# A change to a kernel

A Trainium2 kernel in raw Bass. Each change is traced through the code before it is run; then its result is given, and at the end why.

## The inputs

From the reference program:

~~~python
kernel_name = 'mk_conv_preact_d4_conv_nhwc128_r2_d8515e'
~~~

The reference program's inputs, by name, type and shape:

~~~text
x: float32 [1, 256, 256, 64]
L0_conv_Wa1: float32 [64, 16]
L0_conv_ba1: float32 [16]
L0_conv_Wa2: float32 [64, 16]
L0_conv_ba2: float32 [16]
L0_conv_Wb1: float32 [64, 16]
L0_conv_bb1: float32 [16]
L0_conv_Wb2: float32 [64, 16]
L0_conv_bb2: float32 [16]
L0_conv_ln2_g: float32 [16]
L0_conv_ln2_b: float32 [16]
L0_conv_Wg: float32 [64, 64]
L0_conv_bg: float32 [64]
L0_conv_Wz: float32 [16, 64]
L0_conv_bz: float32 [64]
L1_conv_mask: float32 [1, 256, 256]
L1_conv_pi_w: float32 [64, 64]
L1_conv_gi_w: float32 [64, 64]
L1_conv_pi_b: float32 [64]
L1_conv_gi_b: float32 [64]
L1_conv_po_w: float32 [64, 32]
L1_conv_go_w: float32 [64, 32]
L1_conv_po_b: float32 [64]
L1_conv_go_b: float32 [64]
L1_conv_ni_w: float32 [64]
L1_conv_ni_b: float32 [64]
L1_conv_no_w: float32 [32]
L1_conv_no_b: float32 [32]
L2_conv_norm_in_w: float32 [64]
L2_conv_norm_in_b: float32 [64]
L2_conv_g_in_w: float32 [128, 64]
L2_conv_p_in_w: float32 [128, 64]
L2_conv_g_out_w: float32 [64, 64]
L2_conv_norm_out_w: float32 [64]
L2_conv_norm_out_b: float32 [64]
L2_conv_p_out_w: float32 [64, 64]
L3_conv_src_mask: float32 [1, 256]
L3_conv_norm_scale: float32 [64]
L3_conv_norm_bias: float32 [64]
L3_conv_W_left: float32 [64, 64]
L3_conv_b_left: float32 [64]
L3_conv_W_right: float32 [64, 64]
L3_conv_b_right: float32 [64]
L3_conv_W_lgate: float32 [64, 64]
L3_conv_b_lgate: float32 [64]
L3_conv_W_rgate: float32 [64, 64]
L3_conv_b_rgate: float32 [64]
L3_conv_W_ogate: float32 [64, 64]
L3_conv_b_ogate: float32 [64]
L3_conv_out_norm_scale: float32 [64]
L3_conv_out_norm_bias: float32 [64]
L3_conv_W_out: float32 [64, 64]
L3_conv_b_out: float32 [64]
~~~

## The kernel

This version passes the check below. Parts that the changes do not touch are left out, as marked.

~~~python
from contextlib import ExitStack
import numpy as np
import concourse.bass as bass
# ... lines 4 to 10 stand in the diff
P = 128
N = 256
C = 64
HALF = N * N // 2
T = 512
NT = HALF // T
# ... lines 17 to 24 stand in the diff
def constants():
    k = np.zeros((P, K_ALL), np.float32)
    row = np.arange(P)
    k[:, K_ID:K_ID + P] = np.eye(P)
    for at, n in ((K_C64, 64), (K_C32, 32), (K_C16, 16)):
# ... lines 30 to 35 stand in the diff
        for j in range(JP if nq == 1 else tiles):
            for part in range(3):
                for q in range(nq):
                    for h in range(2):
                        col = K_SEL + (at + j) * P + q * 2 * cz + h * cz
                        if nq == 1:
# ... lines 42 to 46 left out
def known(eng, value):
    return value if isinstance(value, int) else eng.snap(value)
def at_least(eng, sem, value):
    if not isinstance(value, int) or value > 0:
        eng.wait_ge(sem, value)
class Steps:
    def __init__(self, sem):
        self.sem, self.n = sem, 0
    def done(self, instruction):
        instruction.then_inc(self.sem, 1)
        self.n += 1
    def wait(self, eng):
        at_least(eng, self.sem, self.n)
# ... lines 60 to 63 left out
WEIGHTS = RAW + ["zc"]
SLOT = {name: n for n, name in enumerate(WEIGHTS)}
# ... lines 66 to 79 left out
BIAS = {name: n for n, (name, _, _) in enumerate(FOLDED)}
PROJECTIONS = {1: ["gi", "pi"], 2: ["g2", "p2"], 3: ["g3", "p3"]}
OUTPUT_GATE = {2: "go2", 3: "go3"}
STACKED = ["g2", "p2", "g3", "p3"]
class Core:
    def __init__(self, nc, ctx, ins, out):
        self.nc, self.ins, self.out = nc, ins, out
        self.spent = []
        def sb(name, shape, dt=F32):
            return ctx.enter_context(nc.sbuf_tensor(name, shape, dt))
        self.xT = sb("xT", [P, HALF])
        self.w = sb("w", [P, len(WEIGHTS), P])
# ... lines 92 to 108 stand in the diff
        self.gate_d = nc.dram_tensor("gate_rows", (P, PITCH), F32).ap()
        self.rstd_d = nc.dram_tensor("rstd_parts", (3, 2 * HALF), BF16).ap()
    def area(self, shape, at, dt=F32):
        n = int(np.prod(shape))
        words = n if dt == F32 else (n + 1) // 2
        ap = self.work[:, at:at + words]
        if dt != F32:
            ap = ap.bitcast(dt)
        if len(shape) == 2:
            ap = ap.rearrange("p (a b) -> p a b", a=shape[0])
        if len(shape) == 3:
            ap = ap.rearrange("p (a b c) -> p a b c", a=shape[0], b=shape[1])
        assert at + words <= self.work.shape[1], (shape, at)
        return ap, at + words
    def sems(self, phase, names):
        if not self.spent or self.spent[-1][0] != phase:
            if len(self.spent) >= 2:
                for s in self.spent[-2][1]:
                    self.nc.gpsimd.sem_clear(s)
            if len(self.spent) >= 3:
                for s in self.spent[-3][1]:
                    self.nc.release_semaphore(s)
            self.spent.append((phase, []))
        found = [self.nc.alloc_semaphore(f"{phase}_{n}") for n in names.split()]
        self.spent[-1][1].extend(found)
        return found
# ... lines 135 to 150 left out
        for name, raw, at in (("g2", "g_in_w", 0), ("p2", "p_in_w", 0), ("go2", "g_out_w", h * C),
                              ("pout", "p_out_w", h * C)):
            put(name, h * C, at, ins[f"L2_conv_{raw}"].T)
        for name, raw, at in (("g3", "lgate", 0), ("g3", "rgate", C), ("p3", "left", 0), ("p3", "right", C),
                              ("go3", "ogate", h * C), ("wout", "out", h * C)):
            put(name, h * C, at, ins[f"L3_conv_W_{raw}"])
    return w
def vector_layout(ins):
# ... lines 159 to 163 left out
    layer = {**dict.fromkeys(VECTORS[1:5], "L0"), **dict.fromkeys(VECTORS[5:13], "L1"),
             **dict.fromkeys(VECTORS[13:17], "L2"), **dict.fromkeys(VECTORS[17:], "L3")}
    for name, l in layer.items():
        sides = {"b_gates": ("b_lgate", "b_rgate"), "b_values": ("b_left", "b_right")}.get(name, (name,))
        raw = np.concatenate([ins[f"{l}_conv_{side}"] for side in sides])
        v[:, VEC[name]] = np.tile(raw, P // raw.shape[0])
    return v
def load_weights(core):
    nc, ins, bank = core.nc, core.ins, core.bank
    consts, at = core.area([K_ALL], 0)
    zc_t, at = core.area([P], at)
    w = lambda name: core.w[:, SLOT[name], :]
    col = lambda name: core.vec[:, VEC[name]:VEC[name] + 1]
    def columns(names, first=0, last=None):
        at = SLOT[names[0]]
        return core.w[:, at + first:at + (last or len(names)), :].rearrange("p n m -> p (n m)")
    cuts = [(n, a, min(a + 4, len(f[0]))) for n, f in enumerate(FOLDS) for a in range(0, len(f[0]), 4)]
    with ExitStack() as ctx:
        landed, placed, zc_made, bias_mm, bias_sb, turned, scaled, centred, kept = core.sems(
# ... lines 183 to 185 left out
        def _(sp):
            sp.dma_start(core.w[:, 0:len(RAW), :], ins["weights"]).then_inc(landed, 16)
            sp.dma_start(core.vec[:, :], ins["vectors"]).then_inc(landed, 16)
        @block.tensor
        def _(pe):
            pe.wait_ge(landed, 48)
            for n, (name, _, shift) in enumerate(FOLDED):
                rows = slice(0, C if name in STACKED else P)
                mm = pe.matmul(bank[0][:, n:n + 1], w(name)[rows, :], col(shift)[rows, :], start=True, stop=True)
            mm.then_inc(bias_mm, 1)
            pe.wait_ge(zc_made, 1)
            pe.transpose(bank[1][:, 0:P], zc_t, consts[:, K_ID:K_ID + P]).then_inc(turned, 1)
            for n, (f, first, last) in enumerate(cuts):
# ... lines 199 to 201 left out
                pe.matmul(bank[2 + n % 4][:, 0:(last - first) * P], consts[:, centre:centre + P],
                          columns(names, first, last), start=True, stop=True).then_inc(centred, 1)
        @block.vector
        def _(dve):
            dve.wait_ge(landed, 48)
            dve.tensor_scalar(zc_t, consts[:, K_C64:K_C64 + P], col("out_norm_scale"), None,
                              ALU.mult).then_inc(zc_made, 1)
            dve.wait_ge(bias_mm, 1)
            for names, _, scale, _, _ in FOLDS:
                dve.tensor_scalar(columns(names), columns(names), col(scale), None, ALU.mult).then_inc(scaled, 1)
            for n, (name, b, _) in enumerate(FOLDED):
                if b:
                    ins_ = dve.tensor_tensor(core.bias[:, n:n + 1], bank[0][:, n:n + 1], col(b), ALU.add)
                else:
                    ins_ = dve.tensor_copy(core.bias[:, n:n + 1], bank[0][:, n:n + 1])
                ins_.then_inc(bias_sb, 1)
            dve.wait_ge(turned, 1)
            dve.tensor_copy(w("zc"), bank[1][:, 0:P]).then_inc(placed, 1)
            dve.tensor_copy(core.sel[:, :, :].rearrange("p a b -> p (a b)"), consts[:, K_SEL:K_ALL]).then_inc(placed, 1)
        @block.scalar
        def _(act):
# ... lines 223 to 229 stand in the diff
                nc.scalar.copy(columns(FOLDS[f][0], first, last), bank[2 + n % 4][:, 0:(last - first) * P]
                               ).then_inc(kept, 1)
def enter(core):
    nc, bank = core.nc, core.bank
    KC = 8
    x = core.ins["x"].rearrange("a (h p) (n k) c -> (a n) p h k c", h=2, k=KC)
    loads = N // KC
    xin, at = core.area([4, 2 * KC * C], 0)
    xpix, at = core.area([4, KC * 2 * C], at)
    xT = core.xT[:, :].rearrange("q (p k) -> q p k", k=N)
    with ExitStack() as ctx:
        paired_v, paired_a, turned, kept, counted = core.sems("enter", "paired_v paired_a turned kept counted")
        landed = core.sems("enter", "in0 in1 in2 in3")
# ... lines 243 to 249 left out
        def pairs(i, b):
            return (paired_v, paired_a)[b % 2], 2 * i + b // 2 + 1
        def pair(eng, copy, i, b):
            eng.wait_ge(landed[b], 32 * i + 32)
            at_least(eng, turned, 8 * i + 2 * b - 6)
            copy(xpix[:, b, :].rearrange("p (k h c) -> p h k c", k=KC, h=2),
                 xin[:, b, :].rearrange("p (h k c) -> p h k c", k=KC, h=2)).then_inc(pairs(i, b)[0], 1)
# ... lines 257 to 261 left out
        def _(sp):
            def load(i, b):
                n_at = known(sp, 4 * i + b)
                if not isinstance(i, int):
                    sem, value = pairs(i, b)
# ... lines 267 to 273 left out
        def _(pe):
            def turn(i, b):
                sem, value = pairs(i, b)
                pe.wait_ge(sem, value)
                for half in range(2):
                    at_least(pe, kept, 8 * i + 2 * b + half - 7)
                    for k in range(4):
                        at = (4 * half + k) * P
                        mm = pe.transpose(bank[2 * b + half][:, k * P:(k + 1) * P], xpix[:, b, at:at + P],
# ... lines 283 to 317 left out
def fold_group_norm(core, layer):
    nc, bank = core.nc, core.bank
    f = core.fold
    mean_var, gmean, dev, spread, gvar, r, b = (f[:, 0:2], f[:, 2:3], f[:, 3:4], f[:, 4:5], f[:, 5:6], f[:, 6:7], f[:, 7:8])
    b12, bg, ub = f[:, 8:9], f[:, 9:10], f[:, 10:11]
    w = lambda name: core.w[:, SLOT[name], :]
    with ExitStack() as ctx:
        dve_s, pe_s, pow_s = core.sems(f"fold{layer}", "dve pe pow")
        block = ctx.enter_context(nc.Block())
        @block.vector
        def _(dve):
            step = Steps(dve_s)
# ... lines 330 to 332 left out
            step.wait(dve)
            step.done(dve.tensor_tensor(dev, mean_var[:, 0:1], gmean, ALU.subtract))
            step.wait(dve)
            step.done(dve.scalar_tensor_tensor(out=spread, in0=dev, scalar=dev, in1=mean_var[:, 1:2],
                                               op0=ALU.mult, op1=ALU.add))
            dve.wait_ge(pe_s, 2)
            step.done(dve.tensor_scalar(gvar, bank[1][:, 0:1], core.cols[:, 0:1], None, ALU.add))
            dve.wait_ge(pow_s, 1)
            step.done(dve.scalar_tensor_tensor(out=b, in0=gmean, scalar=-1.0, in1=r, op0=ALU.mult, op1=ALU.mult))
            if layer == 0:
                dve.wait_ge(pe_s, 4)
                step.done(dve.tensor_scalar(w("w12"), w("w12"), r, None, ALU.mult))
                step.done(dve.tensor_scalar(w("wg"), w("wg"), r, None, ALU.mult))
                step.done(dve.tensor_tensor(b12, bank[2][:, 0:1], core.vec[:, VEC["b12"]:VEC["b12"] + 1], ALU.add))
                step.done(dve.tensor_tensor(bg, bank[3][:, 0:1], core.vec[:, VEC["bg"]:VEC["bg"] + 1], ALU.add))
            else:
# ... lines 349 to 363 stand in the diff
            pool.wait_ge(dve_s, 5)
            pool.tensor_tensor(r, gvar, core.cols[:, 2:3], ALU.pow).then_inc(pow_s, 1)
        @block.tensor
        def _(pe):
            pe.wait_ge(dve_s, 1)
            pe.matmul(bank[0][:, 0:1], core.grp[:, :], mean_var[:, 0:1], start=True, stop=True).then_inc(pe_s, 1)
# ... lines 370 to 378 left out
def project0(core, b12):
    nc, bank, xT = core.nc, core.bank, core.xT
    first, at = core.area([4, T], 0)
    prod, at = core.area([4, T], at)
    hid, at = core.area([4, T], at)
    wst = core.w[:, SLOT["w12"], :]
    dst = core.hid_d[0:64, 0:HALF].rearrange("q (n s t) -> n q s t", s=8, t=T)
# ... lines 386 to 391 left out
    with ExitStack() as ctx:
        mm, one, two, act_s = core.sems("proj0", "mm one two act")
        stored = core.sems("proj0", "st0 st1 st2 st3")
        block = ctx.enter_context(nc.Block())
        @block.tensor
        def _(pe):
            def pair(p, b):
                for k in range(2):
                    t = 2 * p + k
                    at_least(pe, two, t - 3)
                    pe.matmul(bank[2 * (b % 2) + k][:, :], wst, xT[:, ds(t * T, T)], start=True,
                              stop=True).then_inc(mm, 1)
            each_pair(pe.Fori, pair)
        @block.scalar
        def _(act):
            def factors(p, b):
                for k in range(2):
                    t, f = 2 * p + k, 2 * (b % 2) + k
                    act.wait_ge(mm, t + 1)
                    at_least(act, two, t - 3)
                    nc.scalar.activation(first[0:64, f, :], bank[f][0:64, :], ACT.Identity,
                                         bias=b12[0:64, :]).then_inc(one, 1)
            def sigmoid(p, b):
                act.wait_ge(two, 2 * p + 2)
                at_least(act, stored[b], 8 * (p - b))
                nc.scalar.activation(hid[:, b, :], prod[:, b, :], ACT.Sigmoid).then_inc(act_s, 1)
            def pair(p, b):
                factors(p, b)
                if not (isinstance(p, int) and p == 0):
                    sigmoid(p - 1, (b - 1) % 4)
# ... lines 422 to 424 left out
        def _(dve):
            def pair(p, b):
                for k in range(2):
                    f = 2 * (b % 2) + k
                    dve.wait_ge(one, 2 * p + k + 1)
                    at_least(dve, act_s, p - 3)
                    dve.scalar_tensor_tensor(out=prod[64 * k:64 * k + 64, b, :], in0=bank[f][64:128, :],
                                             scalar=b12[64:128, :], in1=first[0:64, f, :], op0=ALU.add,
                                             op1=ALU.mult).then_inc(two, 1)
            each_pair(dve.Fori, pair)
        @block.sync
        def _(sp):
            with sp.Fori(0, NT // 8) as i:
                for b in range(4):
                    i_at = known(sp, i)
                    sp.wait_ge(act_s, 4 * i + b + 1)
                    for k in range(2):
                        sp.dma_start(dst[ds(i_at, 1), :, 2 * b + k, :].rearrange("a q t -> q (a t)"),
# ... lines 443 to 680 stand in the diff
        landed, rep, made = core.sems(f"mask{layer}", "landed rep made")
        block = ctx.enter_context(nc.Block())
        if layer == 1:
            @block.sync
            def _(sp):
                sp.dma_start(mask, core.ins["L1_conv_mask"].rearrange("a (h p) k -> p (a h) k", h=2)).then_inc(landed, 16)
            @block.tensor
            def _(pe):
                pe.wait_ge(landed, 16)
                for kk in range(2):
                    for r in range(2):
                        mm = pe.transpose(core.bank[0][:, kk * N + r * P:kk * N + r * P + P],
                                          mask[:, r, kk * P:kk * P + P], core.ident[:, :])
                mm.then_inc(rep, 1)
            @block.vector
            def _(dve):
                dve.wait_ge(rep, 1)
                dve.tensor_copy(mask_t, core.bank[0][:, :]).then_inc(made, 1)
                dve.wait_ge(made, 1)
            return
        m = core.ins["L3_conv_src_mask"]
        m2, at = core.area([P], 6000)
        m1, at = core.area([N], at)
        ones, at = core.area([P], at)
# ... lines 705 to 710 left out
        def _(pe):
            pe.wait_ge(landed, 32)
            pe.transpose(core.bank[0][:, 0:2], m2[0:2, :], core.ident[0:2, 0:2]).then_inc(rep, 1)
            pe.wait_ge(made, 1)
            pe.matmul(core.bank[1][:, 0:N], ones[0:1, :], m1[0:1, :], start=True, stop=True).then_inc(rep, 1)
        @block.vector
        def _(dve):
            dve.memset(ones[0:1, :], 1.0).then_inc(made, 1)
            dve.wait_ge(rep, 1)
            dve.tensor_copy(mcol, core.bank[0][:, 0:2]).then_inc(made, 1)
            dve.wait_ge(rep, 2)
            dve.wait_ge(made, 2)
            dve.tensor_tensor(msq, mcol, mcol, ALU.mult).then_inc(made, 1)
# ... lines 724 to 726 left out
def mix(core, layer, part, channels, rows, offsets, turns, z_row, cz, mask, mask_t, sums):
    nc, bank = core.nc, core.bank
    s1, s2 = sums
    shift, msq = core.fold[:, 11:12], core.fold[:, 8:10]
    at = 4 * 2 * N
    ab, at = core.area([8, 2 * N], at)
    tt, at = core.area([4, 2 * N], at)
    zs, at = core.area([2, 2 * N], at)
    sq, at = core.area([2, 2 * N], at)
    src = [r.rearrange("(h m) (p k) -> m p h k", h=2, k=N) for r in rows]
# ... lines 737 to 739 left out
    TB = [[bank[0], bank[1]], [bank[2], bank[3]]]
    ZB = [bank[4], bank[5]]
    with ExitStack() as ctx:
        (masked_a, masked_b, turn_mm, ta_sb, tb_sb, z_mm, z_sb, sq_sb, s1_sb, s2_sb, begun, shifted) = core.sems(
            f"mix{layer}{part}", "masked_a masked_b turn_mm ta_sb tb_sb z_mm z_sb sq_sb s1_sb s2_sb begun shifted")
        landed = core.sems(f"mix{layer}{part}", "in0 in1 in2 in3")
        stored = core.sems(f"mix{layer}{part}", "st0 st1")
# ... lines 747 to 756 left out
        def exists(c):
            return not isinstance(c, int) or 0 <= c < channels
# ... lines 759 to 902 left out
    at = 4 * 2 * N
    root, at = core.area([2 * N], at)
    var, at = core.area([2 * N], at)
    rec, at = core.area([2 * N], at)
    parts, at = core.area([3, 2 * N], at, BF16)
    eps = core.cols[:, 1:2] if layer == 3 else core.cols[:, 0:1]
    flat_mask = mask.rearrange("p h k -> p (h k)")
    with ExitStack() as ctx:
        dve_s, ready, rooted, split, stored = core.sems(f"var{layer}", "dve ready rooted split stored")
# ... lines 912 to 947 left out
def finish(core, layer, nq, bg):
    nc, bank, xT = core.nc, core.bank, core.xT
    cz = C // nq
    J = SETS[nq]
    sets = NT // nq
    groups = sets // J
    out_w = {0: [f"wz{q}" for q in range(4)], 1: ["po0", "po1"], 2: ["pout"], 3: ["wout"]}[layer]
    stored_gate = layer >= 2
    FAC, GB, OB = [bank[0], bank[1]], [bank[2], bank[3]], bank[4:8]
    z, at = core.area([2, J, T], 0)
    gate, at = core.area([2, J, T] if stored_gate else [4, T], at)
    parts, at = core.area([2, T], at, BF16)
    zn, at = core.area([2, T], at)
    TERMS = 2 if stored_gate else 4
    term, at = core.area([TERMS, T], at)
    w = lambda name: core.w[:, SLOT[name], :]
    bias = lambda name: core.bias[:, BIAS[name]:BIAS[name] + 1]
# ... lines 965 to 985 left out
        at = j * nq + q - n
# ... lines 987 to 997 left out
    with ExitStack() as ctx:
        fac_mm, zn_sb, gate_mm, gate_sb, out_mm, term_sb, x_sb, stat_sb, cen_mm, cen_sb, zeroed = core.sems(
            f"fin{layer}", "fac_mm zn_sb gate_mm gate_sb out_mm term_sb x_sb stat_sb cen_mm cen_sb zeroed")
# ... lines 1001 to 1033 left out
            def factor(g, e, j):
                if j == 0:
                    pe.wait_ge(landed[e], 8 * z_loads * (g - e) + 16 * z_loads)
                at_least(pe, zn_sb, g * J + j - 1)
                pe.matmul(FAC[j % 2][:, :], core.sel[:, SEL[nq] + j, :], parts[:, e, :], start=True,
                          stop=True).then_inc(fac_mm, 1)
# ... lines 1040 to 1102 left out
        def _(dve):
            def statistics(g, j, q):
                t = number(g, j, q)
                dve.wait_ge(x_sb, t + 1)
                dve.bn_stats(core.stats[:, ds(t, 1), :].rearrange("p a s -> p (a s)"),
                             xT[:, columns(g, j, q)]).then_inc(stat_sb, 1)
            def normed(g, e, j):
                s = g * J + j
                if j == 0:
                    dve.wait_ge(landed[e], 8 * z_loads * (g - e) + 16 * z_loads)
                dve.wait_ge(fac_mm, s + 1)
                at_least(dve, out_mm if layer < 3 else cen_mm, nq * (s - 1))
                dve.tensor_tensor(zn[:, j % 2, :], FAC[j % 2][:, :], z[:, e, j, :], ALU.mult).then_inc(zn_sb, 1)
# ... lines 1116 to 1132 left out
            def one_set(g, e, j):
# ... lines 1134 to 1136 left out
                if layer == 3:
                    gated(g, e, j)
                    before = earlier(g, j, 0, 2)
# ... lines 1140 to 1142 left out
                for q in range(nq):
# ... lines 1144 to 1149 left out
                    before = earlier(g, j, q, 2)
# ... lines 1151 to 1161 left out
def leave(core):
    nc, bank = core.nc, core.bank
    KC = 8
    dst = core.out.rearrange("a (h p) (n k) c -> (a n) p h k c", h=2, k=KC)
    stores = N // KC
    res, at = core.area([4, 2 * KC * C], 0)
    xT = core.xT[:, :].rearrange("q (p k) -> q p k", k=N)
# ... lines 1169 to 1174 left out
    with ExitStack() as ctx:
        turned, kept_a, kept_v = core.sems("leave", "turned kept_a kept_v")
        stored = core.sems("leave", "st0 st1 st2 st3")
# ... lines 1178 to 1180 left out
        def _(pe):
            for n in range(stores):
                for half in range(2):
                    at_least(pe, kept[half], n - 3)
                    for k in range(4):
                        mm = pe.transpose(bank[2 * (n % 4) + half][:, k * P:(k + 1) * P],
                                          xT[:, :, n * KC + 4 * half + k], core.ident[:, :])
                    mm.then_inc(turned, 1)
        def keep(half, eng, copy):
            def one(n, b):
                eng.wait_ge(turned, 2 * n + half + 1)
# ... lines 1192 to 1203 left out
        def _(sp):
            with sp.Fori(0, stores // 4) as i:
                for b in range(4):
# ... lines 1207 to 1209 left out
                    for h in range(2):
                        sp.dma_start(dst[ds(at, 1), :, h, :, :].rearrange("a p k c -> p (a k c)"),
                                     res[:, b, h * KC * C:(h + 1) * KC * C]).then_inc(stored[b], 16)
            for s in stored:
                sp.wait_ge(s, 8 * stores)
def build(nc, ins, out):
    with ExitStack() as ctx:
        core = Core(nc, ctx, ins, out)
        sums = [core.area([2 * N], n * 2 * N)[0] for n in range(2)]
        mask, at = core.area([2, N], 2 * 2 * N)
        mask_t, _ = core.area([2 * N], at)
        rows = lambda first, n: core.hid_d[first:first + n, 0:HALF]
        load_weights(core)
        enter(core)
        b12, bg, _, _ = fold_group_norm(core, 0)
        project0(core, b12)
        mix(core, 0, 0, 16, (rows(0, 64), rows(0, 64)), (0, 16), (True, False), 0, 16, None, None, sums)
# ... lines 1227 to 1245 stand in the diff
        finish(core, 3, 1, None)
        leave(core)
def kernel(**inputs):
    import concourse.bacc as bacc
    from concourse.bass_utils import run_bass_kernel_spmd
    nc = bacc.Bacc("TRN2", target_bir_lowering=False, num_devices=1)
# ... lines 1252 to 1254 left out
    for name, a in {**used, "weights": weight_layout(inputs), "vectors": vector_layout(inputs),
# ... lines 1256 to 1258 left out
        ins[name] = nc.dram_tensor(f"in_{name}", a.shape, mybir.dt.from_np(a.dtype), kind="ExternalInput").ap()
# ... lines 1260 to 1263 left out
~~~

## The check

Each version is built for the chip and then run in the instruction-level simulator with its race detector on. The run must end, and the outputs must be finite and agree with the reference within bounds. A version can fail by a data race, a semaphore race, a deadlock, NaN or inf, wrong values, a read of memory that it has not written, or a refusal by the build. The simulator fills memory that was never written with NaN and refuses most reads of bytes that still belong to an earlier tile.

## Change 1, to the kernel above

~~~diff
--- before.py
+++ after.py
@@ -4,7 +4,6 @@
 from concourse import mybir
 F32 = mybir.dt.float32
 BF16 = mybir.dt.bfloat16
-F32R = mybir.dt.float32r
 ALU = mybir.AluOpType
 ACT = mybir.ActivationFunctionType
 ds = bass.ds
@@ -17,8 +16,10 @@
 JP = 16
 SETS = {1: 4, 2: 4, 4: 2}
 PITCH = HALF + 1024
-K_ID, K_C64, K_C32, K_C16, K_GRP, K_SUM, K_EPS5, K_EPS6, K_POW, K_SEL = (
-    0, 128, 256, 384, 512, 640, 702, 703, 704, 705)
+WIN = 2 * (JP - 1) + 32
+K_ID, K_C64, K_C32, K_C16, K_GRP, K_SUM = 0, 128, 256, 384, 512, 640
+K_EPS5 = K_SUM + 2 * WIN
+K_EPS6, K_POW, K_SEL = K_EPS5 + 1, K_EPS5 + 2, K_EPS5 + 3
 NSEL = JP + SETS[2] + SETS[4]
 K_ALL = K_SEL + NSEL * P
 SEL = {1: 0, 2: JP, 4: JP + SETS[2]}
@@ -30,6 +31,7 @@
         k[:, at:at + P] = np.eye(P) - (row[:, None] // n == row[None] // n) / n
     k[:, K_GRP:K_GRP + P] = (row[:, None] % C // 2 == row[None] % C // 2) / 4
     k[row, K_SUM + 2 * (JP - 1) + row // C] = 1 / C
+    k[row, K_SUM + WIN + 2 * (JP - 1) + 1 - row // C] = 1 / C
     k[:, K_EPS5], k[:, K_EPS6], k[:, K_POW] = 1e-5, 1e-6, -0.5
     for nq, at in SEL.items():
         cz, tiles = C // nq, SETS[nq]
@@ -92,17 +94,14 @@
         self.ident = sb("ident", [P, P])
         self.c64 = sb("c64", [P, P])
         self.grp = sb("grp", [P, P])
-        self.summer = sb("summer", [P, 2 * (JP - 1) + 32], F32R)
+        self.summer = sb("summer", [P, 2 * WIN])
         self.cols = sb("cols", [P, 3])
         self.sel = sb("sel", [P, NSEL, P], BF16)
         self.vec = sb("vec", [P, len(VECTORS)])
         self.bias = sb("bias", [P, len(FOLDED)])
         self.stats = sb("stats", [P, NT, 6])
         self.fold = sb("fold", [P, 16])
-        self.w_hi = sb("w_hi", [P, 2, P], F32R)
-        self.w_lo = sb("w_lo", [P, 2, P], F32R)
-        self.x_parts = sb("x_parts", [P, 4, 2, T], F32R)
-        self.work = sb("work", [P, 10752])
+        self.work = sb("work", [P, 15296])
         self.bank = [ctx.enter_context(nc.psum_tensor(f"bank{n}", [P, T], F32)) for n in range(8)]
         self.hid_d = nc.dram_tensor("hidden_rows", (2 * P, PITCH), F32).ap()
         self.z_d = nc.dram_tensor("z_rows", (P, PITCH), F32).ap()
@@ -223,7 +222,7 @@
             act.dma_start(consts, ins["constants"]).then_inc(landed, 16)
             act.wait_ge(landed, 48)
             for dst, at, n in ((core.ident, K_ID, P), (core.c64, K_C64, P), (core.grp, K_GRP, P),
-                               (core.summer, K_SUM, 2 * (JP - 1) + 32), (core.cols, K_EPS5, 3)):
+                               (core.summer, K_SUM, 2 * WIN), (core.cols, K_EPS5, 3)):
                 nc.scalar.copy(dst[:, :], consts[:, at:at + n]).then_inc(placed, 1)
             for n, (f, first, last) in enumerate(cuts):
                 act.wait_ge(centred, n + 1)
@@ -349,15 +348,7 @@
                 step.done(dve.tensor_scalar(w("center"), core.c64[:, :], r, None, ALU.mult))
                 dve.wait_ge(pe_s, 3)
                 step.done(dve.tensor_copy(ub, bank[2][:, 0:1]))
-                names = PROJECTIONS[layer]
-                raw = core.w[:, SLOT[names[0]]:SLOT[names[0]] + len(names), :]
-                hi, lo = core.w_hi[:, 0:len(names), :], core.w_lo[:, 0:len(names), :]
-                step.done(dve.tensor_scalar(hi, raw, r, None, ALU.mult))
-                step.wait(dve)
-                step.done(dve.scalar_tensor_tensor(out=lo, in0=raw, scalar=r, in1=hi.bitcast(F32), op0=ALU.mult,
-                                                   op1=ALU.subtract))
-                if layer in OUTPUT_GATE:
-                    name = OUTPUT_GATE[layer]
+                for name in PROJECTIONS[layer] + ([OUTPUT_GATE[layer]] if layer in OUTPUT_GATE else []):
                     step.done(dve.tensor_scalar(w(name), w(name), r, None, ALU.mult))
         @block.gpsimd
         def _(pool):
@@ -443,238 +434,243 @@
                                      hid[64 * k:64 * k + 64, b, :]).then_inc(stored[b], 16)
             for s in stored:
                 sp.wait_ge(s, 32 * (NT // 8))
-def project(core, layer, gates, values, ub, gmean):
+def project(core, layer, gate_w, value_w, ogate_w, ub, gmean):
     nc, bank, xT = core.nc, core.bank, core.xT
-    stacked = layer >= 2
-    NG, NV = len(gates), len(values)
-    LAG = 3
-    SPLIT = 9
-    U, STAT, VB = bank[0:2], bank[2], bank[6:8]
+    stacked = ogate_w is not None
+    NV = 2 if stacked else 1
+    NG = 3 if stacked else 1
+    STEP = 2 * NG
+    H = 8
+    LEAD = 3
+    U, STAT = [bank[0], bank[1], bank[4], bank[5]], [bank[2], bank[6]]
     FAC = [bank[3], bank[2]]
-    GB = [bank[4], bank[5], bank[0], bank[1]]
-    h, at = core.area([4, T], 0)
+    GB = [bank[4], bank[5], bank[0], bank[1]] if stacked else [bank[4], bank[5]]
+    VB = bank[6:8] if stacked else [bank[6], bank[7], bank[0], bank[1]]
+    h, at = core.area([H, T], 0)
     sq = h
-    rows, at = core.area([T], at)
-    rec, rest, sd = (rows[32 * n:32 * n + 32, :] for n in range(3))
-    three, at = core.area([T], at, BF16)
+    sd, at = core.area([T], at)
+    rec, at = core.area([T], at)
+    rest, at = core.area([T], at)
+    three, at = core.area([3, T], at, BF16)
     parts, at = core.area([NT // JP, T], at, BF16)
     res, at = core.area([4, NG * T], at)
-    x_parts = core.x_parts
     groups = NT // JP
-    eps = core.cols[0:32, 1:2] if layer == 3 else core.cols[0:32, 0:1]
+    eps = core.cols[:, 1:2] if layer == 3 else core.cols[:, 0:1]
     w = lambda name: core.w[:, SLOT[name], :]
-    rows_of = [slice(0, C), slice(C, 2 * C)] if stacked else [slice(0, P)]
     bias = lambda name: core.bias[:, BIAS[name]:BIAS[name] + 1]
-    w_part = {name: (core.w_hi[:, n, :], core.w_lo[:, n, :]) for n, name in enumerate(PROJECTIONS[layer])}
-    gate_of = [NG - NV + v for v in range(NV)]
+    lower, upper = slice(0, C), slice(C, 2 * C)
     result = lambda j, m: res[:, j % 4, m * T:m * T + T]
-    group_parts = lambda g: parts[:, ds(g, 1), :].rearrange("p a t -> p (a t)")
-    dsts = ([core.gate_d, core.hid_d[0:P, :], core.hid_d[P:2 * P, :]] if stacked else [core.hid_d[0:P, :]])
-    def statistics(loop, body):
-        for g in range(2):
-            for j in range(JP):
-                body(g, j)
-        with loop(2, groups) as g:
-            for j in range(JP):
-                body(g, j)
-    def projections(loop, body):
-        for j in range(JP):
+    stores = (NG, NG + 1)
+    def pairs(loop, body):
+        for j in range(0, JP, 2):
             body(0, j)
         with loop(1, groups - 1) as g:
-            for j in range(JP):
+            for j in range(0, JP, 2):
                 body(g, j)
-        for j in range(JP):
+        for j in range(0, JP, 2):
             body(groups - 1, j)
-    def within(t, n=NT):
-        return not isinstance(t, int) or t < n
+    def exists(t):
+        return not isinstance(t, int) or t < NT
     with ExitStack() as ctx:
-        (u_mm, sq_sb, sq_hi_sb, sq_lo_sb, sum_mm, sd_sb, split_s, fac_mm, h_sb, hi_sb, lo_sb, gate_mm, val_mm,
-         gate_sb, val_sb, zeroed) = core.sems(f"proj{layer}", "u_mm sq_sb sq_hi_sb sq_lo_sb sum_mm sd_sb split fac_mm "
-                                              "h_sb hi_sb lo_sb gate_mm val_mm gate_sb val_sb zeroed")
+        (u_mm, sq_sb, sum_mm, sd_sb, rec_sb, split, fac_mm, h_sb, gate_mm, val_mm, gate_sb, val_sb, zeroed) = core.sems(
+            f"proj{layer}", "u_mm sq_sb sum_mm sd_sb rec_sb split fac_mm h_sb gate_mm val_mm gate_sb val_sb zeroed")
+        parts_in = core.sems(f"proj{layer}", "parts0 parts1")
         stored = core.sems(f"proj{layer}", "st0 st1 st2 st3")
         block = ctx.enter_context(nc.Block())
-        def buffer_free(eng, t):
-            if isinstance(t, int) and t < 4:
-                eng.wait_ge(sum_mm, NT - 3 + t)
-            else:
-                eng.wait_ge(val_mm, NV * (t - 3))
-        def high(act, t, j):
-            act.wait_ge(h_sb, t + 1)
-            buffer_free(act, t)
-            nc.scalar.copy(x_parts[:, j % 4, 0, :], h[:, j % 4, :]).then_inc(hi_sb, 1)
         @block.tensor
         def _(pe):
-            def mean_square(t, g, j):
-                pe.wait_ge(sq_lo_sb, t + 1)
-                if j == 0:
-                    at_least(pe, sd_sb, g)
-                window = core.summer[:, 2 * (JP - 1 - j):2 * (JP - 1 - j) + 32]
-                pe.matmul(STAT[0:32, :], window, x_parts[:, j % 4, 0, :], start=(j == 0), stop=False)
-                pe.matmul(STAT[0:32, :], window, x_parts[:, j % 4, 1, :], start=False,
-                          stop=(j == JP - 1)).then_inc(sum_mm, 1)
-            def statistic(g, j):
+            def two_tiles(outs, weights, movings, made):
+                for out, x, first, second in ((outs[0], movings[0], lower, upper), (outs[1], movings[1], upper, lower)):
+                    pe.matmul(out[first, :], weights[lower, lower], x[lower, :], start=True, stop=True)
+                    pe.matmul(out[second, :], weights[upper, upper], x[upper, :], start=True,
+                              stop=True).then_inc(made, 1)
+            def centered(s):
+                for k in range(2):
+                    at_least(pe, sq_sb, 4 * (s - 1) + 2 * k + 2)
+                    columns = [(JP * (2 * k + n) + s) * T for n in range(2)]
+                    two_tiles(U[2 * k:2 * k + 2], w("center"), [xT[:, at:at + T] for at in columns], u_mm)
+            def mean_squares(s):
+                pe.wait_ge(sq_sb, 4 * s + 4)
+                for q in range(4):
+                    window = WIN * (q % 2) + 2 * (JP - 1 - s)
+                    mm = pe.matmul(STAT[s // 8][32 * q:32 * q + 32, :], core.summer[:, window:window + 32],
+                                   sq[:, 4 * (s % 2) + q, :], start=(s % 8 == 0), stop=(s % 8 == 7))
+                mm.then_inc(sum_mm, 1)
+            def factor(t, g, j):
+                if isinstance(t, int) and t in (0, JP // 2):
+                    pe.wait_ge(parts_in[t // (JP // 2)], 16 * 12)
+                if isinstance(t, int) and t == 1:
+                    pe.wait_ge(sd_sb, 1)
+                at_least(pe, h_sb, t - 1)
+                pe.matmul(FAC[j % 2][:, :], core.sel[:, SEL[1] + j, :],
+                          parts[:, ds(g, 1), :].rearrange("p a t -> p (a t)"), start=True, stop=True).then_inc(fac_mm, 1)
+            def ahead(g, j):
+                if not exists(g * JP + j):
+                    return
+                if j < JP:
+                    factor(g * JP + j, g, j)
+                else:
+                    factor((g + 1) * JP + j - JP, g + 1, j - JP)
+            def both_halves(outs, name, j, made):
+                for out, r in zip(outs, (lower, upper)):
+                    pe.matmul(out[:, :], w(name)[r, :], h[r, j % H, :], start=True, stop=True).then_inc(made, 1)
+            def gate_banks(n):
+                return [GB[n % 4], GB[(n + 1) % 4]]
+            def pair(g, j):
                 t = g * JP + j
-                at_least(pe, sq_sb, t - 1)
-                pe.matmul(U[j % 2][:, :], w("center"), xT[:, ds(t * T, T)], start=True, stop=True).then_inc(u_mm, 1)
-                if j >= LAG:
-                    mean_square(t - LAG, g, j - LAG)
-                elif not (isinstance(g, int) and g == 0):
-                    mean_square(t - LAG, g - 1, j - LAG + JP)
-            def factor(t, g, j):
-                if j == 0:
-                    pe.wait_ge(split_s, SPLIT * (g + 1))
-                if isinstance(t, int) and t == 1:
-                    pe.wait_ge(sd_sb, groups)
-                at_least(pe, h_sb, t - 1)
-                pe.matmul(FAC[j % 2][:, :], core.sel[:, SEL[1] + j, :], group_parts(g), start=True,
-                          stop=True).then_inc(fac_mm, 1)
-            def products(outs, name, j, rows, made):
-                w_hi, w_lo = w_part[name]
-                hi, lo = x_parts[:, j % 4, 0, :], x_parts[:, j % 4, 1, :]
-                terms = ((w_hi, hi), (w_lo, hi), (w_hi, lo))
-                for k, (weights, moving) in enumerate(terms):
-                    for out, r in zip(outs, rows):
-                        mm = pe.matmul(out, weights[r, :], moving[r, :], start=(k == 0), stop=(k == 2))
-                        if k == 2:
-                            mm.then_inc(made, 1)
-            def projection(g, j):
-                t = g * JP + j
-                if j < JP - 3:
-                    factor(t + 3, g, j + 3)
-                elif within(g + 1, groups):
-                    factor(t + 3, g + 1, j + 3 - JP)
-                pe.wait_ge(lo_sb, t + 1)
-                bank_of = lambda m: GB[(NG * j + m) % 4][:, :]
-                if stacked:
-                    at_least(pe, gate_sb, NG * t - 3)
-                    pe.matmul(bank_of(0), w(gates[0]), h[:, j % 4, :], start=True, stop=True).then_inc(gate_mm, 1)
-                at_least(pe, gate_sb, NG * t + NG - 4)
-                products([bank_of(m) for m in gate_of], gates[-1], j, rows_of, gate_mm)
-                at_least(pe, val_sb, NV * t if stacked else t - 1)
-                products([VB[(NV * j + v) % 2][:, :] for v in range(NV)], values[0], j, rows_of, val_mm)
-            statistics(pe.Fori, statistic)
+                first = isinstance(t, int) and t == 0
+                for n in range(2):
+                    ahead(g, j + LEAD + n)
+                if first:
+                    pe.wait_ge(sq_sb, NT)
+                if not stacked:
+                    pe.wait_ge(h_sb, t + 2)
+                    two = [h[:, j % H, :], h[:, j % H + 1, :]]
+                    at_least(pe, gate_sb, t)
+                    two_tiles(GB, w(gate_w), two, gate_mm)
+                    at_least(pe, val_sb, t - 2)
+                    if first:
+                        pe.wait_ge(sd_sb, 2)
+                    two_tiles([VB[j % 4], VB[j % 4 + 1]], w(value_w), two, val_mm)
+                    return
+                n = 3 * t
+                k = 3 * j
+                pe.wait_ge(h_sb, t + 1)
+                at_least(pe, gate_sb, n - 2)
+                both_halves(gate_banks(k), gate_w, j, gate_mm)
+                at_least(pe, val_sb, 2 * t)
+                if first:
+                    pe.wait_ge(sd_sb, 2)
+                both_halves(VB, value_w, j, val_mm)
+                pe.wait_ge(h_sb, t + 2)
+                at_least(pe, gate_sb, n)
+                two_tiles(gate_banks(k + 2), w(ogate_w), [h[:, j % H, :], h[:, j % H + 1, :]], gate_mm)
+                at_least(pe, gate_sb, n + 2)
+                both_halves(gate_banks(k + 4), gate_w, j + 1, gate_mm)
+                at_least(pe, val_sb, 2 * t + 2)
+                both_halves(VB, value_w, j + 1, val_mm)
+            for s in range(JP):
+                centered(s)
+                if s:
+                    mean_squares(s - 1)
             factor(0, 0, 0)
-            for t in range(NT - LAG, NT):
-                mean_square(t, groups - 1, t % JP)
             factor(1, 0, 1)
+            mean_squares(JP - 1)
             factor(2, 0, 2)
-            projections(pe.Fori, projection)
+            pairs(pe.Fori, pair)
         @block.scalar
         def _(act):
-            def high_square(t, j):
-                act.wait_ge(sq_sb, t + 1)
-                at_least(act, sum_mm, t - 3)
-                nc.scalar.copy(x_parts[:, j % 4, 0, :], sq[:, j % 4, :]).then_inc(sq_hi_sb, 1)
-            def root(g):
-                act.wait_ge(sum_mm, JP * g + JP)
-                at_least(act, split_s, SPLIT * (g - 1) + 4)
-                nc.scalar.activation(sd, STAT[0:32, :], ACT.Sqrt, bias=eps).then_inc(sd_sb, 1)
-            def statistic(g, j):
+            def squares(s):
+                at_least(act, sum_mm, s - 1)
+                for q in range(4):
+                    act.wait_ge(u_mm, 4 * s + q + 1)
+                    nc.scalar.activation(sq[:, 4 * (s % 2) + q, :], U[q][:, :], ACT.Square, bias=ub).then_inc(sq_sb, 1)
+            def root(x):
+                act.wait_ge(sum_mm, 8 * (x + 1))
+                at_least(act, rec_sb, x)
+                nc.scalar.activation(sd, STAT[x][:, :], ACT.Sqrt, bias=eps).then_inc(sd_sb, 1)
+            def pair(g, j):
                 t = g * JP + j
-                behind = not (isinstance(g, int) and g == 0)
-                if j == LAG and behind:
-                    root(g - 1)
-                act.wait_ge(u_mm, t + 1)
-                at_least(act, sq_lo_sb, t - 3)
-                nc.scalar.activation(sq[:, j % 4, :], U[j % 2][:, :], ACT.Square, bias=ub).then_inc(sq_sb, 1)
-                if j or behind:
-                    high_square(t - 1, j - 1)
-            def projection(g, j):
-                t = g * JP + j
-                if within(t + 2):
-                    high(act, t + 2, j + 2)
-                for m in range(NG):
-                    act.wait_ge(gate_mm, NG * t + m + 1)
-                    if m == 0:
-                        at_least(act, stored[j % 4], 16 * NG * (JP // 4 * g + j // 4))
-                    nc.scalar.activation(result(j, m), GB[(NG * j + m) % 4][:, :],
-                                         ACT.Sigmoid, bias=bias(gates[m])).then_inc(gate_sb, 1)
-            statistics(act.Fori, statistic)
-            high_square(NT - 1, NT - 1)
-            high(act, 0, 0)
-            root(groups - 1)
-            high(act, 1, 1)
-            projections(act.Fori, projection)
+                before = lambda n: 16 * stores[n] * (JP // 4 * g + j // 4)
+                def sigmoid(n, name, tile, column):
+                    act.wait_ge(gate_mm, NG * t + n + 1)
+                    nc.scalar.activation(result(tile, column), GB[(NG * j + n) % len(GB)][:, :], ACT.Sigmoid,
+                                         bias=bias(name)).then_inc(gate_sb, 1)
+                at_least(act, stored[j % 4], before(0))
+                if not stacked:
+                    sigmoid(0, gate_w, j, 0)
+                    at_least(act, stored[j % 4 + 1], before(1))
+                    sigmoid(1, gate_w, j + 1, 0)
+                    return
+                sigmoid(0, gate_w, j, 1)
+                sigmoid(1, gate_w, j, 2)
+                sigmoid(2, ogate_w, j, 0)
+                at_least(act, stored[j % 4 + 1], before(1))
+                sigmoid(3, ogate_w, j + 1, 0)
+                sigmoid(4, gate_w, j + 1, 1)
+                sigmoid(5, gate_w, j + 1, 2)
+            for s in range(JP):
+                squares(s)
+                if s == 9:
+                    root(0)
+            root(1)
+            pairs(act.Fori, pair)
         @block.gpsimd
         def _(pool):
-            def low(t, j):
-                pool.wait_ge(hi_sb, t + 1)
-                buffer_free(pool, t)
-                pool.tensor_tensor(x_parts[:, j % 4, 1, :], h[:, j % 4, :], x_parts[:, j % 4, 0, :].bitcast(F32),
-                                   ALU.subtract).then_inc(lo_sb, 1)
-            def projection(g, j):
-                if within(g * JP + j + 2):
-                    low(g * JP + j + 2, j + 2)
-            low(0, 0)
-            low(1, 1)
-            projections(pool.Fori, projection)
+            a, b, c = (three[:, n, :] for n in range(3))
+            for x in range(2):
+                pool.wait_ge(rec_sb, x + 1)
+                if x:
+                    pool.wait_ge(parts_in[0], 16 * 12)
+                pool.tensor_copy(a, rec).then_inc(split, 1)
+                pool.wait_ge(split, 4 * x + 1)
+                pool.tensor_tensor(rest, rec, a, ALU.subtract).then_inc(split, 1)
+                pool.wait_ge(split, 4 * x + 2)
+                pool.tensor_copy(b, rest).then_inc(split, 1)
+                pool.wait_ge(split, 4 * x + 3)
+                pool.tensor_tensor(c, rest, b, ALU.subtract).then_inc(split, 1)
         @block.vector
         def _(dve):
-            def split(g, step):
-                a, b, c = (three[32 * n:32 * n + 32, :] for n in range(3))
-                if step < 4:
-                    if step == 0:
-                        dve.wait_ge(sd_sb, g + 1)
-                    k = slice(step * T // 4, (step + 1) * T // 4)
-                    dve.reciprocal(rec[:, k], sd[:, k]).then_inc(split_s, 1)
-                    return
-                dve.wait_ge(split_s, SPLIT * g + step)
-                if step == 4:
-                    dve.tensor_copy(a, rec).then_inc(split_s, 1)
-                if step == 5:
-                    dve.tensor_tensor(rest, rec, a, ALU.subtract).then_inc(split_s, 1)
-                if step == 6:
-                    dve.tensor_copy(b, rest).then_inc(split_s, 1)
-                if step == 7:
-                    dve.tensor_tensor(c, rest, b, ALU.subtract).then_inc(split_s, 1)
-                if step == 8:
-                    dve.tensor_copy(group_parts(g)[0:96, :], three[0:96, :]).then_inc(split_s, 1)
-            def statistic(g, j):
-                t = g * JP + j
-                dve.wait_ge(sq_hi_sb, t + 1)
-                at_least(dve, sum_mm, t - 3)
-                dve.tensor_tensor(x_parts[:, j % 4, 1, :], sq[:, j % 4, :], x_parts[:, j % 4, 0, :].bitcast(F32),
-                                  ALU.subtract).then_inc(sq_lo_sb, 1)
-                if LAG < j <= LAG + SPLIT and not (isinstance(g, int) and g == 0):
-                    split(g - 1, j - LAG - 1)
+            def inverse(x):
+                dve.wait_ge(sd_sb, x + 1)
+                at_least(dve, split, 4 * x)
+                dve.reciprocal(rec, sd).then_inc(rec_sb, 1)
             def normed(t, j):
                 dve.wait_ge(fac_mm, t + 1)
-                if isinstance(t, int) and t < 4:
-                    dve.wait_ge(sum_mm, NT - 3 + t)
-                elif stacked:
-                    dve.wait_ge(gate_mm, NG * (t - 3))
-                else:
-                    dve.wait_ge(lo_sb, t - 3)
-                dve.scalar_tensor_tensor(out=h[:, j % 4, :], in0=xT[:, ds(t * T, T)], scalar=gmean,
+                if isinstance(t, int) and t < LEAD:
+                    dve.wait_ge(sum_mm, JP - 1)
+                if isinstance(t, int) and t == LEAD:
+                    dve.wait_ge(sum_mm, JP)
+                dve.scalar_tensor_tensor(out=h[:, j % H, :], in0=xT[:, ds(t * T, T)], scalar=gmean,
                                          in1=FAC[j % 2][:, :], op0=ALU.subtract, op1=ALU.mult).then_inc(h_sb, 1)
-            def projection(g, j):
+            def tile(g, j):
                 t = g * JP + j
-                if within(t + 3):
-                    normed(t + 3, j + 3)
-                if isinstance(g, int) and g == 0 and j < SPLIT:
-                    split(groups - 1, j)
+                if exists(t + LEAD):
+                    normed(t + LEAD, j + LEAD)
                 for m in range(NV):
                     dve.wait_ge(val_mm, NV * t + m + 1)
-                    dve.wait_ge(gate_sb, NG * t + gate_of[m] + 1)
-                    r = result(j, gate_of[m])
-                    dve.scalar_tensor_tensor(out=r, in0=VB[(NV * j + m) % 2][:, :], scalar=bias(values[m]),
+                    n = NG * (t - j % 2) + (4 * (j % 2) + m if stacked else j % 2)
+                    dve.wait_ge(gate_sb, n + 1)
+                    r = result(j, m + 1 if stacked else 0)
+                    dve.scalar_tensor_tensor(out=r, in0=VB[(NV * j + m) % len(VB)][:, :], scalar=bias(value_w),
                                              in1=r, op0=ALU.add, op1=ALU.mult).then_inc(val_sb, 1)
+            def pair(g, j):
+                tile(g, j)
+                tile(g, j + 1)
             dve.memset(parts, 0.0).then_inc(zeroed, 1)
-            dve.wait_ge(zeroed, 1)
-            statistics(dve.Fori, statistic)
-            for t in range(3):
+            inverse(0)
+            for t in range(LEAD):
                 normed(t, t)
-            projections(dve.Fori, projection)
+            inverse(1)
+            pairs(dve.Fori, pair)
         @block.sync
         def _(sp):
+            sp.wait_ge(zeroed, 1)
+            for x in range(2):
+                for n, step in enumerate((1, 3, 4)):
+                    sp.wait_ge(split, 4 * x + step)
+                    for q in range(4):
+                        sp.dma_start(parts[32 * n + 16 * x:32 * n + 16 * x + 16, q, :],
+                                     three[32 * q + 16 * x:32 * q + 16 * x + 16, n, :]).then_inc(parts_in[x], 16)
             with sp.Fori(0, NT // 4) as i:
                 for k in range(4):
                     at = known(sp, (4 * i + k) * T)
+                    def swapped(dst, src):
+                        if k % 2 == 0:
+                            sp.dma_start(dst[:, ds(at, T)], src).then_inc(stored[k], 16)
+                            return
+                        sp.dma_start(dst[lower, ds(at, T)], src[upper, :]).then_inc(stored[k], 16)
+                        sp.dma_start(dst[upper, ds(at, T)], src[lower, :]).then_inc(stored[k], 16)
                     sp.wait_ge(val_sb, i * (4 * NV) + NV * (k + 1))
-                    for m in range(NG):
-                        sp.dma_start(dsts[m][:, ds(at, T)], result(k, m)).then_inc(stored[k], 16)
-            for s in stored:
-                sp.wait_ge(s, 16 * NG * (NT // 4))
+                    if not stacked:
+                        swapped(core.hid_d[0:P, :], result(k, 0))
+                        continue
+                    for m in range(2):
+                        sp.dma_start(core.hid_d[m * P:m * P + P, ds(at, T)], result(k, m + 1)).then_inc(stored[k], 16)
+                    sp.wait_ge(gate_sb, i * (2 * STEP) + STEP * (k // 2) + 3)
+                    swapped(core.gate_d, result(k, 0))
+            for k, s in enumerate(stored):
+                sp.wait_ge(s, 16 * stores[k % 2] * (NT // 4))
 def make_mask(core, layer, mask, mask_t):
     nc = core.nc
     with ExitStack() as ctx:
@@ -1227,19 +1223,19 @@
         fold_sums(core, 0, 16, mask, sums)
         finish(core, 0, 4, bg)
         _, _, ub, gmean = fold_group_norm(core, 1)
-        project(core, 1, ["gi"], ["pi"], ub, gmean)
+        project(core, 1, "gi", "pi", None, ub, gmean)
         make_mask(core, 1, mask, mask_t)
         mix(core, 1, 0, 16, (rows(0, P), rows(0, P)), (0, 16), (True, True), 0, 32, mask, mask_t, sums)
         mix(core, 1, 1, 16, (rows(0, P), rows(0, P)), (32, 48), (False, False), 16, 32, mask, mask_t, sums)
         fold_sums(core, 1, 32, mask, sums)
         finish(core, 1, 2, None)
         _, _, ub, gmean = fold_group_norm(core, 2)
-        project(core, 2, ["go2", "g2", "g2"], ["p2", "p2"], ub, gmean)
+        project(core, 2, "g2", "p2", "go2", ub, gmean)
         mix(core, 2, 0, 64, (rows(0, 2 * P), rows(0, 2 * P)), (0, C), (True, True), 0, 64, None, None, sums)
         fold_sums(core, 2, 64, mask, sums)
         finish(core, 2, 1, None)
         _, _, ub, gmean = fold_group_norm(core, 3)
-        project(core, 3, ["go3", "g3", "g3"], ["p3", "p3"], ub, gmean)
+        project(core, 3, "g3", "p3", "go3", ub, gmean)
         make_mask(core, 3, mask, mask_t)
         mix(core, 3, 0, 64, (rows(0, 2 * P), rows(0, 2 * P)), (0, C), (False, False), 0, 64, mask, mask_t, sums)
         fold_sums(core, 3, 64, mask, sums)
~~~

### Trace

1. Hunks in order.
 - `F32R` is dropped. `WIN = 62`, so `K_EPS5 = 764`, `K_SEL = 767` and `K_ALL = 3583`. A second window with swapped halves is added to the constants.
 - `Core`: `summer` becomes [P,124] F32; `w_hi`, `w_lo` and `x_parts` go; `work` grows from 10752 to 15296 words.
 - `load_weights` copies `2 * WIN` columns into `summer`.
 - `fold_group_norm` scales the projection weights in place by `r`.
 - `project` is rewritten: statistics in 16 steps of four tiles, `STAT` in banks 2 and 6, the inverse root in two halves, `parts` filled by DMAs on `parts_in`, then pairs of tiles. `build` changes the calls.

2. Space, in bytes per partition. Removed: 248 + 1024 + 1024 + 16384 + 43008 = 61688. Added: 496 + 61184 = 61680. The total falls by 8; with the two `summer` sizes rounded to 32 bytes both sides are 61696. Inside `work` for NG=3: `h` ends at 4096, `sd` 4608, `rec` 5120, `rest` 5632, `three` 6400, `parts` 7424, `res` 13568, below 15296. Space closes.

3. Does the swapped layout keep its meaning? `two_tiles` puts tile 1's x[lower] product in out[upper] and its x[upper] product in out[lower]. `center` is block diagonal in 64s, and `go2` and `go3` are put at `h * C, h * C`. The `gi`/`pi` placement is left out. For odd q, `window = WIN * (q % 2) + ...` uses the window with `1 - row // C`, which undoes the swap: row 32q+2s+half. `swapped` undoes it in the stores for odd k. `ub` comes from `gmean`, equal in both halves by `K_GRP`. Closed on printed lines.

4. Tile positions. K=64 operands begin at 0 or 64, outputs at 0 or 64. The two row tiles write different quadrants of a bank; the Trainium skill (PSUM) puts the measured collision at bank × quadrant and the zero region at bank × written quadrants, so each `start=True` leaves the other half alone. `mean_squares` has M=32 in four quadrants, with start at s=0 and s=8. STAT[0] receives zeros in rows 16 to 31, hence sqrt(eps): finite. Closed.

5. Statistics waits. `centered(s)` waits for `sq_sb` 4(s-1)+2k+2, exactly the squares that read U[2k], U[2k+1]. `squares(s)` waits for `sum_mm` s-1, which frees slots 4(s%2). `root(0)` waits for sum_mm 8, `root(1)` for 16 and `rec_sb` 1. `normed(0..2)` waits for sum_mm 15, so `mean_squares(14)` has read slots 0 to 3; slots 4 to 7 stay for s=15. PE issues `mean_squares(14)`, factor 0, factor 1, `mean_squares(15)`, factor 2. Factor 0 needs `parts_in[0]`, whose chain starts at sum_mm 8. No cycle.

6. Pair loop, stacked. At t=0 PE waits for sq_sb 64 before using banks 4, 5, 0, 1, and for sd_sb 2 before bank 6. Gates n, n+1 wait for gate_sb n-2; n+2, n+3 for n; n+4, n+5 for n+2: each equals the last reader of that bank out of four. Middle trip t=18: n=54, k=6, banks GB[2], GB[3], matching `(NG * j + n) % 4`. Values wait for 2t and 2t+2. Last trip t=62: `ahead(3, 17)` gives 65 and returns. Closed.

7. Unstacked layer 1: gates wait for gate_sb t with two banks; values wait for val_sb t-2 with four banks. Bank 6 waits for sd_sb 2, banks 0 and 1 come after sq_sb 64. Closed.

8. Stores. `stores` is (3,4) or (1,2), matching one or two DMAs in `swapped` plus the two value stores. For odd k the `gate_sb` wait is 3 while output gate n=3 needs 4. But `val_sb` for tile j+1 is reached only after DVE waited for gate_sb n+1 with n=4 or 5. Closed by that chain.

9. Now `parts`. SP writes `parts[32 * n + 16 * x:..., q, :]`: for x=0 partitions 0-15, 32-47, 64-79, and for x=1 partitions 16-31, 48-63, 80-95, in each q. PE reads `parts[:, ds(g, 1), :]`, all 128 partitions. The memset precedes through `zeroed`, so nothing unwritten is read. Is every PE read ordered against the x=1 writes?
 - PE waits for `parts_in[0]` at t=0 and for `parts_in[1]` only at t=8. So factors 0 to 7 must complete before the x=1 DMAs begin.
 - The x=1 chain: `sp.wait_ge(split, 5)` follows Pool's copy, after `rec_sb` 2, after DVE `inverse(1)`, after sd_sb 2, after sum_mm 16.
 - Factors 0 and 1 stand before `mean_squares(15)` on PE, whose matmuls complete in program order by the Trainium skill (TensorE). Ordered.
 - Factor 2 stands after it, but DVE runs `normed(2)`, with `fac_mm` 3, before `inverse(1)`. Ordered.
 - Factor 3 is issued in `pair(0, 0)` with `at_least(pe, h_sb, 2)`. DVE's wait for fac_mm 4 is in `normed(3)`, after `inverse(1)`. Nothing ties factor 3 to SP's DMA.

10. Could another wait cover factors 3 to 7? Their waits are h_sb 2, 3, 4, 5, 6. `h_sb` comes from `normed`, which waits for fac_mm and sum_mm, never for parts_in[1]. Pair 0 waits for sq_sb 64, gate_sb and sd_sb 2; sd_sb 2 is before the DMA, not after it. SP waits only for `split`, and Pool only for `rec_sb`, `split` and `parts_in[0]`. So the write of `parts[16:32, 0, :]` by SP and the read by factors 3 to 7 are unordered both ways. Factors 5 and 6 (`pair(0, 2)`) and 7 fall about when four Pool operations and the DMAs run, so the overlap is also real in time.

11. Is the harm only nominal? For j below 8 the selected rows by the layout are in partitions 0-15 of each part, so the unfinished rows should meet zero weights and remain finite. Values would survive, but the matmul operand covers the bytes being written, and an access-based detector sees a read and a DMA write of the same bytes. Part 0 alone gives the conflict, in group 0.

12. Remaining places. `three` at x=1: Pool waits for `parts_in[0]` 192, all 12 DMAs. `rec`: `inverse(1)` waits for split 4. `h` slot reuse: `normed(t+3)` overwrites tile t-5, and DVE has waited for val_mm of tile t-1. FAC: factor t waits for h_sb t-1; bank 2 at t=1 waits for sd_sb 1. All close.

13. Weighing: deadlock, space, banks and values close on the printed lines. One fault stands, in the first `project` call (layer 1): factor matmuls 3 to 7 read all of `parts[:, 0, :]` while the x=1 DMAs write partitions 16-31, 48-63 and 80-95, and the only wait for `parts_in[1]` is at t=8. The forecast is a data race; a pass would need the detector not to count the zero-weighted rows.

Verdict before the run: it fails with a data race (chance of passing: 17 in 100).

### Result

The version failed with a data race.

~~~text
RaceCondition: Single-core race (core 0)
WRITE(work) without proper synchronization with prior op READ(work) which is PE instruction #829, but this WRITE is only synchronized with PE instructions through #818. The current op is SDMA packets on HWDGE queue of SP (qSPDynamicHW) engines 0,1,2,3,4,5,6,7,8,9,10,11,12,13,14,15 (#241 on engine 0).
Prior Instruction I-3742 :  PE Matmult wait:S[proj1_h_sb]>=4 out=[dt.float32@bank2_set:[[512, 128], [1, 512]]] in=[dt.bfloat16@work_set+12800:[[30592, 128], [1, 512]], dt.bfloat16@sel_set+640:[[2816, 128], [1, 128]]] start_tensor_calc=True stop_tensor_calc=True tile_size=(128, 128) tile_position=(0, 0)  update:S[proj1_fac_mm]++1
Current Instruction I-4930 :  SP DMACopy wait:S[proj1_split]>=5 out=[dt.bfloat16@work_set+502272:[[30592, 16], [1, 512]]] in=[dt.bfloat16@work_set+500736:[[30592, 16], [1, 512]]] queue=qSPDynamicHW mode=Copy oob_is_err=True cce_op=AluOpType.bypass single_packet=False ant_dge_precooked=False  update:S[proj1_parts1]+=16
~~~

## Trying a fix

Steps 9 and 10 found it. I-3742, waiting for `proj1_h_sb` 4, is factor 5; I-4930, waiting for `proj1_split` 5, writes `parts` from partition 16, q=0. The first factor past `LEAD` must wait for `parts_in[1]`; that wait leaves factors 0 to 2 early.

~~~diff
--- before.py
+++ after.py
@@ -498,6 +498,6 @@
                 mm.then_inc(sum_mm, 1)
             def factor(t, g, j):
-                if isinstance(t, int) and t in (0, JP // 2):
-                    pe.wait_ge(parts_in[t // (JP // 2)], 16 * 12)
+                if isinstance(t, int) and t in (0, LEAD):
+                    pe.wait_ge(parts_in[t // LEAD], 16 * 12)
                 if isinstance(t, int) and t == 1:
                     pe.wait_ge(sd_sb, 1)
~~~

Factors 0 to 2 precede the second DMAs through `normed(2)` and `inverse(1)`; factor 3 onward follows all twelve. The new risk is a cycle, but that DMA chain needs only `mean_squares(15)`, `root(1)`, `normed(2)` and Pool, all issued before or beside factor 3. Counts and space stay unchanged, and layers 2 and 3 share the line. What weighs against a pass is a fault hidden in the rewritten phases that the first error stopped short of. Chance of passing: 85 in 100.

The patched version passed the check.

The run confirms that `pe.wait_ge(parts_in[1], 192)` at factor 3 removes the race without a deadlock; the patched version was not run on a chip. It cures the fault by order on the shared bytes, and gives up the overlap of factors 3 to 7 with the second half of `parts`. The forecast's "needs only `mean_squares(15)`, `root(1)`, `normed(2)` and Pool" omits `inverse(1)` on DVE, which comes before factor 3 is needed.

## Why change 1 failed

The message shows the rule: a write and a read of the same bytes by different engines need synchronization (a wait or a barrier) that orders one after the other, and the operand's whole partition range counts, whatever the weights. The message asks for the write after the read; the patch orders factors 3 to 7 after the write instead. Before the change, `dve.tensor_copy(group_parts(g)[0:96, :], three[0:96, :])` filled a group in one instruction, and `pe.wait_ge(split_s, SPLIT * (g + 1))` held its first factor until then.

On a chip the values would likely survive (not run). The earlier passing kernel read complete rows with the same selectors, so factors below 8 give partitions 16-31, 48-63 and 80-95 zero weight. Those bytes are finite before and after the copy. Only the checker objects.

The trace in hindsight. The forecast of the trace was right, by the real cause, and steps 9 and 10 decided it. Step 10 is false in "Pair 0 waits for sq_sb 64, gate_sb and sd_sb 2" for the layer that failed: unstacked, `at_least(pe, gate_sb, t)` with t=0 issues no wait. The finding does not depend on it. Its "SP waits only for `split`" is also inexact: `sp.wait_ge(zeroed, 1)` stands before the DMAs, but it waits for DVE's memset and orders no factor. Step 10's overlap in time was a guess; the message reports missing synchronization, not timing. Step 11 rested on selector lines left out. The failed run settles step 13's doubt that the detector might ignore zero-weighted rows: it counts them.

To carry over. When a buffer is filled in two halves by DMA while matmuls already read it, compare the full partition range of each early read, zero-weighted rows included, with the later half's writes, and look for a wait that orders the write after the read or the read after the write.
